# A change to a kernel

A Trainium2 kernel in raw Bass. Each change is traced through the code before it is run; then its result is given, and at the end why.

## The inputs

The reference program's inputs, by name, type and shape:

~~~text
x: float32 [4, 1024, 256]
ctx_1024: float32 [4, 77, 256]
mask_Bx1xSxS2_if1: int32 [4, 1, 1024, 77]
L0_attn_Wq: float32 [256, 256]
L0_attn_Wk: float32 [256, 256]
L0_attn_Wv: float32 [256, 256]
L0_attn_Wf1: float32 [256, 16]
L0_attn_Wf2: float32 [16, 256]
L0_attn_Wg: float32 [256, 16]
L0_attn_Wo1: float32 [256, 16]
L0_attn_Wo2: float32 [16, 256]
L0_attn_ln_w: float32 [256]
L0_attn_Wout: float32 [256, 256]
L0_xattn_Wq: float32 [256, 256]
L0_xattn_Wk: float32 [256, 256]
L0_xattn_Wv: float32 [256, 256]
L0_xattn_Wo: float32 [256, 256]
L0_xattn_bo: float32 [256]
L0_ffn_centroids: float32 [8, 256]
L0_ffn_routing_bias: float32 [8]
L0_ffn_Wfc_r: float32 [8, 1024, 256]
L0_ffn_Wproj_r: float32 [8, 256, 1024]
L0_ffn_Wfc_sh: float32 [2, 1024, 256]
L0_ffn_Wproj_sh: float32 [2, 256, 1024]
~~~

## The kernel

This version passes the check below. Parts that the changes do not touch are left out, as marked.

~~~python
from contextlib import ExitStack
import concourse.bass as bass
from concourse import mybir
F32 = mybir.dt.float32
I32 = mybir.dt.int32
ALU = mybir.AluOpType
ACT = mybir.ActivationFunctionType
AX = mybir.AxisListType
B, N, D = 4, 1024, 256
H, HD = 16, 16
SK = 77
NSH, NR, F = 2, 8, 1024
NE = NSH + NR
P = 128
KC = D // P
FG = F // P
W = B * P
TILES = N // P
QH = 4
HV, HC = 8, 4
CH = 2
NV = 2 * CH
NCH = 32
SB = CH * NCH
NSB = N // SB
R = P // SB
Q = P // NCH
# ... lines 28 to 33 stand in the diff
MAX_PASSES = W // P
LN_EPS = 1e-5
# ... lines 36 to 41 left out
MOVES = 2 * B
# ... lines 43 to 47 left out
EXPERTS = range(NE)
LATE = NE - 5
STEP = 8
ROUTE = 25
def decoder_layer(nc, x, xT, ctxT, mask, wkv, wqr, wf1, wf2, wg, wo1, wo2, ln_w, wout,
                  cqT, ckT, cvT, coT, cbo, centT, rbias, wfcT, wpT, out):
    with ExitStack() as ctx:
        def sb(name, shape, dt=F32):
            return ctx.enter_context(nc.sbuf_tensor(name, shape, dt))
        def sem(name):
            return ctx.enter_context(nc.semaphore(name))
        ident, twice = sb("ident", [P, P]), sb("twice", [P, P])
        before, ones = sb("before", [P, P]), sb("ones", [P, P])
# ... lines 61 to 66 left out
        w_kv = sb("w_kv", [P, KC, 2 * D])
        w_q = sb("w_q", [P, KC, D])
        w_f1 = sb("w_f1", [P, KC, HD])
        low_rank = sb("low_rank", [4 * HD + 1, D])
        w_f2, w_o2, c_bo = low_rank[0:HD], low_rank[2 * HD:3 * HD], low_rank[4 * HD:4 * HD + 1]
        w_g = sb("w_g", [P, KC, H])
        w_o1 = sb("w_o1", [P, KC, HD])
        w_out = sb("w_out", [P, KC, D])
        lnw = sb("lnw", [P, KC])
# ... lines 76 to 82 stand in the diff
        x1 = sb("x1", [P, B, D])
        xtf = sb("xtf", [P, KC, W])
        qT = sb("qT", [P, KC, W])
        imask = sb("imask", [P, B, SK], I32)
        cap = sb("cap", [P, B, SK])
        probs = sb("probs", [P, B, H, SK])
        least = sb("least", [P, B, H])
# ... lines 90 to 96 stand in the diff
        gate = sb("gate", [P, B, D])
        x2 = x1
        xo1T = qT[2 * HD:3 * HD, 0]
        o_rows = sb("o_rows", [P, B, D])
# ... lines 101 to 103 left out
        chosen = sb("chosen", [P, B + 1, NR])
# ... lines 105 to 110 left out
        first_row = sb("first_row", [P, NR])
        row_of = sb("row_of", [P, 2, B])
        rows = sb("rows", [P, 2, 2, B], I32)
# ... lines 114 to 120 stand in the diff
        hT = sb("hT", [P, FG // 2, W])
        hR = hT[:, 0:2].rearrange("p a (g n) -> p (a g) n", n=P)
        xg_rows = sb("xg_rows", [P, D])
        xg = sb("xg", [P, KC, P])
        y = sb("y", [P, D])
        y_back = sb("y_back", [P, 2, B, D])
# ... lines 127 to 134 stand in the diff
        beta = sb("beta", [P, CH, H])
        zp = sb("zp", [P, CH, D])
# ... lines 137 to 140 left out
        coef = sb("coef", [P, CH, H, NV])
# ... lines 142 to 150 left out
        osum = sb("osum", [P, NCH, CH, HV])
        otm = sb("otm", [P, CH, H, 2, HV])
        ps = ctx.enter_context(nc.psum_tensor("ps", [P, 8, 512], F32))
        in_rows = [nc.dram_tensor(f"in_rows{i}", (REGION * P, D), F32, kind="Internal").ap() for i in range(2)]
        out_rows = [nc.dram_tensor(f"out_rows{i}", (REGION * P, D), F32, kind="Internal").ap() for i in range(2)]
# ... lines 156 to 168 stand in the diff
         gelu_done, y_ps, y_sb, y_stored, y_complete, gathered, combined, rows_zeroed) = map(sem, """
            attn_w_in xattn_w_in ctx_in xt_in expert_in0 expert_in1 tile_in mask_in o_stored out_stored
# ... lines 171 to 177 stand in the diff
            y_complete gathered combined rows_zeroed""".split())
        expert_in, expert_used = (expert_in0, expert_in1), (expert_used0, expert_used1)
        ln_stats, ln_seen, ln_mv, ln_rstd, ln_out = ([sem(f"{what}{kind}") for kind in range(4)] for what in
                                                     ("stats", "stats_seen", "mv", "rstd", "norm"))
        LN_GATE, LN_1, LN_2, LN_3 = range(4)
# ... lines 183 to 189 left out
        def row(v):
            return v.rearrange("(a n) -> a n", a=1)
        def later(sb_at):
            return not isinstance(sb_at, int) or sb_at > 0
# ... lines 194 to 203 left out
        def _(sp):
# ... lines 205 to 223 left out
            def store_tile(m):
                sp.wait_ge(ln_out[LN_3], m * B + B)
                sp.dma_start(one(out, m).rearrange("m g b d -> g (m b) d"), y_out[:, :, :]).then_inc(out_stored, 16)
# ... lines 227 to 234 left out
            def period(p, m=None, f=None, load=None, bound=False, stored=None, ahead=R, stores=(None,) * R):
                def xt(j):
# ... lines 237 to 253 left out
                used(f, LATE + 3)
                used(f, LATE + 4)
                used(m, 0)
                if bound:
                    xt(1)
                used(m, 1)
                used(m, 2)
                if f is not None:
                    store_tile(f)
                used(m, 3)
                if bound:
                    if stored is not None:
                        store_tile(stored)
                    for e in EXPERTS[4:8]:
                        used(m, e)
                outputs(1)
                if not bound:
                    used(m, 4)
                elif m < TILES - 1:
                    used(m, 8)
                    used(m, 9)
            sp.sem_inc(o_stored, 1)
            sp.sem_inc(out_stored, 1)
            load_xt(0)
            for dst, src in ((w_f1, wf1), (w_g, wg), (w_kv, wkv), (w_q, wqr)):
                sp.dma_start(dst[:, :, :], chunked(src)).then_inc(attn_w_in, 16)
            sp.dma_start(w_f2, wf2).then_inc(attn_w_in, 16)
            for b in range(B):
                sp.dma_start(hT[:, 0:KC, b * SK:(b + 1) * SK], chunked(ctxT[b])).then_inc(ctx_in, 16)
            sp.dma_start(hT[:, 2].rearrange("p (c n) -> p c n", c=KC), chunked(ckT)).then_inc(ctx_in, 16)
            sp.dma_start(hT[:, 3].rearrange("p (c n) -> p c n", c=KC), chunked(cvT)).then_inc(ctx_in, 16)
            load_xt(1)
            load_tile(0)
            for dst, src in ((c_q[:, :, :], cqT), (c_o[:, :, :], coT), (cent[:, :, 0], centT), (cent[:, :, 1], centT), (w_o1[:, :, :], wo1), (w_out[:, :, :], wout)):
# ... lines 288 to 294 stand in the diff
            sp.wait_ge(pool_const, 1)
            for dst in (*in_rows, *out_rows):
                sp.dma_start(dst.rearrange("(p r) d -> p r d", p=P), o_rows[:, 0:1].to_broadcast([P, REGION, D])
# ... lines 298 to 305 left out
            period(8, 7, bound=True, stored=6, ahead=0)
            store_tile(7)
            sp.wait_ge(out_stored, 16 * TILES + 1)
# ... lines 309 to 333 stand in the diff
                        i = nc.tensor.transpose(ps[:, A0 + c, b * P:(b + 1) * P], src[:, b, c * P:(c + 1) * P], ident[:, :])
# ... lines 335 to 347 left out
            def project_rows(n):
                pe.wait_ge(ln_out[LN_GATE], n * B + B)
# ... lines 350 to 356 left out
            def queries(m):
                pe.wait_ge(ln_out[LN_1], m * B + B)
# ... lines 359 to 366 left out
            def scores(m):
                for b in range(B):
                    for two in range(2):
                        if b:
                            pe.wait_ge(sc_sb, m * (2 * B) + (2 * b + two - 1))
                        for half in range(2):
                            for j in range(2):
                                rows = slice(QK * HD * (2 * two + j), QK * HD * (2 * two + j + 1))
                                i = mm(ps[:, (UP, A0)[two] + j, half * QK * SK:(half + 1) * QK * SK],
                                       qT[rows, half, b * P:(b + 1) * P], keys[rows, half, b].rearrange("p h k -> p (h k)"),
# ... lines 377 to 383 stand in the diff
                        pe.wait_ge(eT_sb, m * (4 * B) + (nth - len(TURNED) + 1))
                    for h in range(QH):
                        i = nc.tensor.transpose(ps[0:SK, TURNED[nth % len(TURNED)], h * P:(h + 1) * P], probs[:, b, q * QH + h], ident[:, :])
                    i.then_inc(eT_ps, 1)
            def weigh_values(m, b):
                pe.wait_ge(eT_sb, m * (4 * B) + (4 * b + 4))
                for h in range(H):
                    rows = slice(h % 8 // 2 * 2 * HD, (h % 8 // 2 + 1) * 2 * HD)
                    i = mm(ps[rows, WEIGHED[h // 8], b * P:(b + 1) * P], vals[:, b, h], eT[0:SK, h], start=h % 2 == 0, stop=h % 2 == 1,
# ... lines 393 to 398 stand in the diff
                    o = ps[:, A0 + b // 2, (b % 2) * D:(b % 2 + 1) * D]
                    mm(o, ones[4 * HD:4 * HD + 1, :], c_bo, start=True, stop=False)
                    for c in range(KC):
                        i = mm(o, xtf[:, c, b * P:(b + 1) * P], c_o[:, c], start=False, stop=c == KC - 1)
                i.then_inc(wo_ps, 1)
            def router(m):
# ... lines 405 to 415 stand in the diff
                mm(count_ps, before[:, :], chosen[:, :, :].rearrange("g b e -> g (b e)"), start=True, stop=False)
                for b in range(B):
# ... lines 418 to 423 stand in the diff
                if e == 0:
                    pe.wait_ge(x2T_sb, m * 2 + 2)
                def up(g):
                    pe.wait_ge(sh_gelu, m * (2 * FG) + (e * FG + g + 1))
                    for c in range(KC):
                        ins = mm(ps[:, UP + g % 2, :], fc[:, par, c, g * P:(g + 1) * P], x2T[:, c],
                                 start=c == 0, stop=c == KC - 1)
                    ins.then_inc(sh_ps, 1)
                def down(g):
# ... lines 433 to 451 stand in the diff
                edges = [pe.value_load(bounds[0:1, e - NSH:e - NSH + 1], min_val=0, max_val=TILES * MAX_ALL)
# ... lines 453 to 461 left out
            def routed(m, e, lo, hi):
                par = e % 2
                pe.wait_ge(expert_in[par], m * (16 * NE) + 32 * (e // 2 + 1))
# ... lines 465 to 481 left out
                pe.wait_ge(y_ps, hi + 1)
                pe.sem_inc(expert_used[par], 1)
# ... lines 484 to 509 stand in the diff
                def start():
                    if bound:
# ... lines 512 to 518 stand in the diff
                def attend():
                    if m is not None:
                        banks_read(1)
# ... lines 522 to 524 left out
                def weigh():
# ... lines 526 to 528 left out
                    if m is not None:
# ... lines 530 to 544 stand in the diff
                    if bound and preps == Q:
# ... lines 546 to 552 stand in the diff
                    banks_read(3)
                    gate_rows(upcoming - FIRST_BOUND)
                if m is not None:
                    own = EXPERTS[NSH:] if bound else EXPERTS[NSH:LATE]
                    bounds_of = load_bounds(m, own)
                    first_rows(m, bounds_of[NSH][0])
# ... lines 559 to 575 stand in the diff
                    i = mm(ps[:, UP + half, 0:B * SK], hT[:, 2, c * D + half * P:c * D + (half + 1) * P], hT[:, c, 0:B * SK],
                           start=c == 0, stop=c == KC - 1)
                i.then_inc(ctx_k_ps, 1)
            for b in range(B):
                for c in range(KC):
                    i = mm(ps[0:SK, ACC + b // 2, (b % 2) * D:(b % 2 + 1) * D], hT[:, c, b * SK:(b + 1) * SK],
                           hT[:, 3, c * D:(c + 1) * D], start=c == 0, stop=c == KC - 1)
                i.then_inc(ctx_v_ps, 1)
            pe.wait_ge(xattn_w_in, 10 * 16)
# ... lines 585 to 593 left out
            period(8, 7, bound=True, preps=0)
# ... lines 595 to 614 stand in the diff
                    fn(dst[:, c], ps[:, A0 + c, :], ACT.Copy, scale=scale).then_inc(done, 1)
            def gate_rows(n):
                out_of_banks(xtf, gx_ps, gx_sb, n)
                act.wait_ge(xo1_ps, n + 1)
                fn(xo1T, ps[2 * HD:3 * HD, A0, :], ACT.Copy).then_inc(xo1_sb, 1)
                act.wait_ge(gate_ps, n + 1)
                fn(halves(gate[:, :, :]), ps[:, A0:A0 + 2, :], ACT.Sigmoid).then_inc(gate_sb, 1)
# ... lines 622 to 635 left out
            def exponentials(m, b):
                act.wait_ge(min_done, m * B + (b + 1))
                for h in range(H):
                    i = fn(probs[:, b, h], probs[:, b, h], ACT.Exp, bias=least[:, b, h:h + 1], scale=-1.0,
                           accum_out=weight_sum[:, b, h:h + 1])
                i.then_inc(exp_done, 1)
            def turn_weights(m, b):
                for q in range(H // QH):
                    nth = b * (H // QH) + q
# ... lines 645 to 663 stand in the diff
                fn(w_tok[:, m % 2, 1], rone[:, 4], ACT.Sigmoid, scale=-1.0).then_inc(w_done, 1)
            def shared(m, e, between=lambda: None):
                for g in range(FG):
                    act.wait_ge(sh_ps, m * (2 * FG) + (e * FG + g + 1))
                    fn(hT[:, g % 4], ps[:, UP + g % 2, :], ACT.Gelu).then_inc(sh_gelu, 1)
                    if g == 3:
                        between()
            def load_bounds(m, experts):
                act.wait_ge(bounds_done, m + 1)
                act.sem_inc(bounds_seen_act, 1)
# ... lines 674 to 678 left out
            def rows_turned(m, n):
                act.wait_ge(turn_ps, n)
                fn(xg[:, :, :].rearrange("p c n -> p (c n)"), ps[:, UP, 0:KC * P], ACT.Copy).then_inc(xg_sb, 1)
# ... lines 682 to 686 left out
            def routed_experts(m, experts, before=()):
                base, bounds_of = load_bounds(m, experts)
                if experts[0] == NSH:
                    first_rows(m, base)
                for i, e in enumerate(experts):
                    if i < len(before):
                        before[i]()
                    routed(m, e, base, *bounds_of[e])
                return bounds_of[experts[-1]][1]
            def routed(m, e, base, lo, hi):
                fn(tiny[:, :], tiny[:, :], ACT.Gelu).then_inc(warm, 1)
                with act.If(lo < hi), act.Fori(lo, hi) as n:
# ... lines 699 to 707 left out
                    act.wait_ge(y_stored, n * 16 + 1)
# ... lines 709 to 776 stand in the diff
                fn(w_out[:, c], w_out[:, c], ACT.Copy, scale=lnw[:, c:c + 1]).then_inc(wout_scaled, 1)
# ... lines 778 to 786 left out
        def _(pool):
# ... lines 788 to 793 left out
            def scatter(m, i):
                k, b = divmod(i, B)
# ... lines 796 to 804 stand in the diff
                    pool.wait_ge(y_complete, m + 1)
                    if m:
                        pool.wait_ge(combined, m * MOVES)
# ... lines 808 to 812 left out
            def preparations(sb_at):
# ... lines 814 to 820 left out
                def k_square():
                    pool.wait_ge(kv_sb, sb_at * CH + CH)
# ... lines 823 to 864 left out
            def prepare(sb_at, i, op):
                if i:
                    pool.wait_ge(prep_pool, prep_before(sb_at) + i)
                op().then_inc(prep_pool, 1)
            def steps(sb_at, keep, following=True, jobs=()):
                ops = list(enumerate(preparations(sb_at + 1))) if following else []
                first = PREP_FROM_SECOND if sb_at % R else PREP_FROM_KEPT if keep else PREP_FROM
                def output_terms(c):
                    pool.wait_ge(copied, (sb_at - KEEP) * NCH + (c + 1))
                    tt(oprod[:, c % 2], SE_out[:, c % 2].unsqueeze(1).to_broadcast([P, CH, HV, EH]),
                       rec_q[:, c].unsqueeze(2).to_broadcast([P, CH, HV, EH]), ALU.mult).then_inc(o_terms, 1)
# ... lines 876 to 887 left out
            def const(ins):
                nonlocal consts
                consts += 1
                ins.then_inc(pool_set, 1)
            def ordered():
                pool.wait_ge(pool_set, consts)
# ... lines 894 to 900 stand in the diff
                                     allow_small_or_imprecise_dtypes=True))
# ... lines 902 to 952 left out
        def _(dve):
            tt = nc.vector.tensor_tensor
            red = nc.vector.tensor_reduce
            def due(t, first, count, at_once=1):
                return [i for i in range(count) if first + i // at_once == t]
# ... lines 958 to 976 left out
            def caps(t, m):
                if t == 0:
                    dve.wait_ge(mask_in, m * 16 + 16)
                    nc.vector.tensor_scalar(cap[:, :, :], imask[:, :, :], 0.0, -HUGE, ALU.not_equal, ALU.mult).then_inc(cap_half, 1)
# ... lines 981 to 983 left out
            def bound_rows(t, n, at):
                for a in due(t, at["gated"], 2, 2):
                    dve.wait_ge(gate_sb, n + 1)
                    dve.wait_ge(o_stored, n * (R * CH * B * 16) + ((FIRST_BOUND * R + R - KEEP) * CH * B * 16 + 1))
                    tt(halves(att)[:, a], halves(o_rows[:, :, :])[:, a], halves(gate[:, :, :])[:, a], ALU.mult).then_inc(gated, 1)
                layer_norm(t, at[LN_GATE], LN_GATE, n, att, att, (gated, n * 2 + 2))
                add_banks(t, at["x_plus"], xin[:, :, :], (wout_ps, n + 1), x_plus)
            def minima(t, m, at):
                for i in due(t, at, 2 * B, 2):
                    b = i // 2
                    if i % 2 == 0:
                        dve.wait_ge(cap_done, m + 1)
                        dve.wait_ge(sc_sb, m * (2 * B) + (2 * b + 2))
                        tt(probs[:, b], probs[:, b], cap[:, b].unsqueeze(1).to_broadcast([P, H, SK]), ALU.max).then_inc(capped, 1)
# ... lines 998 to 1011 stand in the diff
                index = index8[:, :].unsqueeze(1).to_broadcast([P, B, NR])
# ... lines 1013 to 1015 left out
                def then(ins):
                    nonlocal n
                    n += 1
                    ins.then_inc(route, 1)
                def after():
                    dve.wait_ge(route, m * ROUTE + n)
# ... lines 1022 to 1076 left out
                    after()
                    copy(rows[:, m % 2], row_of[:, :, :]).then_inc(rows_done, 1)
# ... lines 1079 to 1084 stand in the diff
                    layer_norm(t, at[LN_1], LN_1, m, xin[:, :, :], x1[:, :, :], (x_plus, n * 2 + 2))
# ... lines 1086 to 1093 stand in the diff
                    if t == at["routing"] + lag:
                        routing(m, part)
            def combine(t, m, at):
                if t == at:
                    dve.wait_ge(acc_sb, m * 2 + 3)
                    dve.wait_ge(w_done, m * 2 + 2)
                    dve.wait_ge(gathered, (m + 1) * (MOVES * 16))
                    for k in range(2):
                        for b in range(B):
                            if k:
                                dve.wait_ge(combined, m * MOVES + b + 1)
                            nc.vector.scalar_tensor_tensor(y_out[:, b], y_back[:, k, b], w_tok[:, m % 2, k, b:b + 1], y_out[:, b],
                                                           ALU.mult, ALU.add).then_inc(combined, 1)
# ... lines 1107 to 1180 left out
            def last_outputs(sb_at):
# ... lines 1182 to 1185 left out
                for i in range(CH):
                    ins = nc.vector.transpose(otm[:, i].rearrange("p h a v -> p v (h a)"), osum[:, :, i].rearrange("p n v -> p v n"))
# ... lines 1188 to 1235 left out
            for t in range(2):
                combine(t, 7, 0)
# ... lines 1238 to 1245 stand in the diff
           L0_ffn_Wproj_sh):
# ... lines 1247 to 1269 left out
~~~

## The check

Each version is built for the chip and then run in the instruction-level simulator with its race detector on. The run must end, and the outputs must be finite and agree with the reference within bounds. A version can fail by a data race, a semaphore race, a deadlock, NaN or inf, wrong values, a read of memory that it has not written, or a refusal by the build. The simulator fills memory that was never written with NaN and refuses most reads of bytes that still belong to an earlier tile. The race detector takes semaphore waits and drains, with what follows from them, as order. Queue order serves between TensorE's matmuls and transposes, except in the row-tile case below; on another engine it does not order a compute instruction's write after an earlier compute instruction's read, whatever the distance. It also counts as data races, when nothing orders them, two engines on one PSUM bank and 32-partition quadrant, reads included; two matmuls from different row tiles of one tiling mode into one bank and quadrant; and two Pool instructions in which different Q7 cores both read or both write the same 16 partitions, the cores being counted from each operand's start partition. A wait on an engine's compute instruction covers its earlier compute instructions. Most reads of SBUF or PSUM bytes last written under another tensor's name are refused, padding included.

## Change 1, to the kernel above

~~~diff
--- before.py
+++ after.py
@@ -28,6 +28,7 @@
 O_FIRST = (3 * N - N) // 3
 KEEP = O_FIRST // SB
 FIRST_BOUND = O_FIRST // P
+SKIPPED = (O_FIRST - KEEP * SB) // CH
 RING = 2
 EH = HD + NV
 QK = 2
@@ -76,7 +77,7 @@
         c_q = sb("c_q", [P, KC, D])
         c_o = sb("c_o", [P, KC, D])
         cent = sb("cent", [P, KC, 2, NR])
-        r_bias = sb("r_bias", [1, 2, NR])
+        r_bias = sb("r_bias", [1, B, 2, NR])
         keys = sb("keys", [P, KC, B, QK, SK])
         vals = sb("vals", [SK, B, H, 2 * HD])
         xin = sb("xin", [P, B, D])
@@ -90,7 +91,7 @@
         eT = sb("eT", [P, H, P])
         att = eT[:, 0:B * D // P].rearrange("g h d -> g (h d)").rearrange("g (b d) -> g b d", b=B)
         weight_sum = sb("weight_sum", [P, B, H])
-        rden = sb("rden", [P, H])
+        rden = sb("rden", [P, B, H, HD])
         stats = sb("stats", [P, B, 6])
         mv = sb("mv", [P, B, 2])
         rstd = sb("rstd", [P, B])
@@ -114,7 +115,6 @@
         pass_base = sb("pass_base", [1, 1])
         edges = sb("edges", [1, NR + 1])
         bounds = sb("bounds", [1, NR + 1], I32)
-        x2f = sb("x2f", [P, B, D])
         x2T = xtf
         fc = sb("fc", [P, 2, KC, F])
         pj = sb("pj", [P, 2, FG, D])
@@ -127,8 +127,8 @@
         y_out = sb("y_out", [P, B, D])
         tiny = sb("tiny", [1, 1])
         xtp = sb("xtp", [P, KC, B, SB])
-        xf1T = sb("xf1T", [HD, P])
-        graw = sb("graw", [P, H])
+        xf1T = sb("xf1T", [HD, CH, P])
+        graw = sb("graw", [P, CH, H])
         vec = sb("vec", [P, CH, 5, D])
         fbuf = sb("fbuf", [P, CH, D])
         qbuf = sb("qbuf", [P, CH, D])
@@ -156,13 +156,14 @@
         ACC, UP, STATE, A0, A1, PRE = 0, 2, 4, 5, 6, 7
         TURNED = UP, UP + 1, A0
         WEIGHED = A1, PRE
+        LOW, KV = (PRE, UP + 1), (A0, A1)
         SE = ps[:, STATE, 0:RING * HV * EH].rearrange("p (r v e) -> p r v e", r=RING, v=HV)
         count_ps = ps[:, PRE, P + H + H:P + H + H + (B + 1) * NR]
         (attn_w_in, xattn_w_in, ctx_in, xt_in, expert_in0, expert_in1, tile_in, mask_in, o_stored, out_stored,
          pool_set, pool_const, dve_const, ctx_k_ps, ctx_v_ps, ctx_done, prep_a_ps, prep_b_ps, xf1_sb, fq_sb,
          kv_sb, sum_seen, prep_pool, block_laid, v_placed, step_done, decayed, copied, o_terms, o_sums, o_ready,
          cap_half, cap_done, x1T_ps, x1T_sb, q_ps, q_sb, sc_ps, sc_sb, capped, min_done, exp_done, eT_ps,
-         eT_sb, rden_done, shares_done, attT_ps, attT_sb, wo_ps, resid, x2T_ps, x2f_sb, x2T_sb, rt_ps, rt_sb,
+         eT_sb, rden_done, attT_ps, spread_ps, spread_sb, attT_sb, wo_ps, resid, x2T_ps, doubled, x2T_sb, rt_ps, rt_sb,
          route, w_done, picked, pos_ps, bounds_done, bounds_seen_pe, bounds_seen_act, gx_ps, gx_sb, xo1_ps,
          xo1_sb, gate_ps, gate_sb, gated, wout_scaled, gT_ps, gT_sb, wout_ps, x_plus, sh_ps, sh_gelu,
          expert_used0, expert_used1, acc_ps, acc_sb, warm, rows_done, scattered, xg_in, turn_ps, xg_sb, up_ps,
@@ -171,7 +172,7 @@
             pool_set pool_const dve_const ctx_k_ps ctx_v_ps ctx_done prep_a_ps prep_b_ps xf1_sb fq_sb kv_sb
             sum_seen prep_pool block_laid v_placed step_done decayed copied o_terms o_sums o_ready cap_half
             cap_done x1T_ps x1T_sb q_ps q_sb sc_ps sc_sb capped min_done exp_done eT_ps eT_sb rden_done
-            shares_done attT_ps attT_sb wo_ps resid x2T_ps x2f_sb x2T_sb rt_ps rt_sb route w_done picked
+            attT_ps spread_ps spread_sb attT_sb wo_ps resid x2T_ps doubled x2T_sb rt_ps rt_sb route w_done picked
             pos_ps bounds_done bounds_seen_pe bounds_seen_act gx_ps gx_sb xo1_ps xo1_sb gate_ps gate_sb
             gated wout_scaled gT_ps gT_sb wout_ps x_plus sh_ps sh_gelu expert_used0 expert_used1 acc_ps
             acc_sb warm rows_done scattered xg_in turn_ps xg_sb up_ps gelu_done y_ps y_sb y_stored
@@ -288,7 +289,7 @@
                 sp.dma_start(dst, chunked(src)).then_inc(xattn_w_in, 16)
             sp.dma_start(w_o2, wo2).then_inc(xattn_w_in, 16)
             sp.dma_start(c_bo, row(cbo)).then_inc(xattn_w_in, 16)
-            sp.dma_start(r_bias[:, 1], row(rbias)).then_inc(xattn_w_in, 16)
+            sp.dma_start(r_bias[:, :, 1], row(rbias).unsqueeze(1).to_broadcast([1, B, NR])).then_inc(xattn_w_in, 16)
             sp.dma_start(lnw[:, :], ln_w.rearrange("(c p) -> p c", p=P), allow_slow_non_contiguous=True).then_inc(xattn_w_in, 16)
             load_expert(0)
             load_expert(1)
@@ -309,25 +310,27 @@
         @block.tensor
         def _(pe):
             mm = nc.tensor.matmul
-            def prepare(sb_at, i):
-                at = sb_at * CH + i
-                xt = [xtp[:, c].rearrange("p b (n i) -> p i b n", i=CH)[:, i] for c in range(KC)]
-                if i == 0:
-                    pe.wait_ge(xt_in, sb_at * (16 * KC) + 16 * KC)
+            def prepare(sb_at):
+                at = sb_at * CH
+                xt = [[xtp[:, c].rearrange("p b (n i) -> p i b n", i=CH)[:, i] for c in range(KC)] for i in range(CH)]
+                pe.wait_ge(xt_in, sb_at * (16 * KC) + 16 * KC)
                 if later(at):
                     pe.wait_ge(kv_sb, at)
-                for c in range(KC):
-                    mm(ps[0:HD, PRE, 0:P], w_f1[:, c], xt[c], start=c == 0, stop=c == KC - 1)
-                for c in range(KC):
-                    ins = mm(ps[:, PRE, P:P + H], xt[c], w_g[:, c], start=c == 0, stop=c == KC - 1)
-                ins.then_inc(prep_a_ps, 1)
-                for c in range(KC):
-                    mm(ps[:, A0, :], xt[c], w_kv[:, c], start=c == 0, stop=c == KC - 1)
-                if isinstance(sb_at, int) and sb_at >= KEEP:
+                for i in range(CH):
                     for c in range(KC):
-                        mm(ps[:, A1, 0:D], xt[c], w_q[:, c], start=c == 0, stop=c == KC - 1)
-                pe.wait_ge(xf1_sb, at * 2 + 2)
-                mm(ps[:, PRE, D:2 * D], xf1T[:, :], w_f2, start=True, stop=True).then_inc(prep_b_ps, 1)
+                        mm(ps[0:HD, LOW[i], 0:P], w_f1[:, c], xt[i][c], start=c == 0, stop=c == KC - 1)
+                    for c in range(KC):
+                        ins = mm(ps[:, LOW[i], P:P + H], xt[i][c], w_g[:, c], start=c == 0, stop=c == KC - 1)
+                    ins.then_inc(prep_a_ps, 1)
+                for i in range(CH):
+                    for c in range(KC):
+                        mm(ps[:, KV[i], :], xt[i][c], w_kv[:, c], start=c == 0, stop=c == KC - 1)
+                    if isinstance(sb_at, int) and sb_at >= KEEP:
+                        for c in range(KC):
+                            mm(ps[:, UP, i * D:(i + 1) * D], xt[i][c], w_q[:, c], start=c == 0, stop=c == KC - 1)
+                for i in range(CH):
+                    pe.wait_ge(xf1_sb, (at + i) * 2 + 2)
+                    mm(ps[:, LOW[i], D:2 * D], xf1T[:, i], w_f2, start=True, stop=True).then_inc(prep_b_ps, 1)
             def turn(src, done):
                 for c in range(KC):
                     for b in range(B):
@@ -377,7 +380,7 @@
                                        start=True, stop=True, tile_position=(rows.start, 0))
                         i.then_inc(sc_ps, 1)
             def turn_weights(m, b):
-                pe.wait_ge(shares_done, m * B + (b + 1))
+                pe.wait_ge(exp_done, m * B + (b + 1))
                 for q in range(H // QH):
                     nth = b * (H // QH) + q
                     if nth >= len(TURNED):
@@ -393,6 +396,14 @@
                            tile_position=(0, rows.start))
                     if b == B - 1 and h % 8 == 7:
                         i.then_inc(attT_ps, 1)
+            def spread_sums(m):
+                pe.wait_ge(rden_done, m + 1)
+                pe.wait_ge(acc_sb, m * 2 + 1)
+                for c in range(KC):
+                    for b in range(B):
+                        i = nc.tensor.transpose(ps[:, ACC + c, b * P:(b + 1) * P],
+                                                rden[:, b, c * 8:(c + 1) * 8].rearrange("p h d -> p (h d)"), ident[:, :])
+                    i.then_inc(spread_ps, 1)
             def project(m):
                 pe.wait_ge(attT_sb, m * 2 + 2)
                 for b in range(B):
@@ -405,11 +416,12 @@
                 pe.wait_ge(ln_out[LN_2], m * B + B)
                 turn(x2, x2T_ps)
                 pe.wait_ge(x2T_sb, m * 2 + 2)
+                mm(ps[:, A0, 0:B * 2 * NR], ones[0:1, :], r_bias[:, :, :, :].rearrange("a b n e -> a (b n e)"), start=True, stop=False)
                 for b in range(B):
                     o = ps[:, A0, b * 2 * NR:(b + 1) * 2 * NR]
                     for c in range(KC):
-                        mm(o, x2T[:, c, b * P:(b + 1) * P], cent[:, c].rearrange("p n e -> p (n e)"), start=c == 0, stop=False)
-                    i = mm(o, ones[0:1, :], r_bias[:, :, :].rearrange("a n e -> a (n e)"), start=False, stop=True)
+                        i = mm(o, x2T[:, c, b * P:(b + 1) * P], cent[:, c].rearrange("p n e -> p (n e)"), start=False,
+                               stop=b == B - 1 and c == KC - 1)
                 i.then_inc(rt_ps, 1)
             def places(m):
                 pe.wait_ge(picked, m + 1)
@@ -418,6 +430,11 @@
                     i = mm(count_ps[:, (b + 1) * NR:(B + 1) * NR], ones[:, :],
                            chosen[:, b].unsqueeze(1).to_broadcast([P, B - b, NR]), start=False, stop=b == B - 1)
                 i.then_inc(pos_ps, 1)
+            def residual(m):
+                pe.wait_ge(acc_sb, m * 2 + 1)
+                for b in range(B):
+                    i = mm(ps[:, ACC + b // 2, (b % 2) * D:(b % 2 + 1) * D], twice[:, :], x2[:, b], start=b % 2 == 0, stop=False)
+                i.then_inc(doubled, 1)
             def shared(m, e, between=lambda: None):
                 par = e % 2
                 pe.wait_ge(expert_in[par], m * (16 * NE) + 32 * (e // 2 + 1))
@@ -433,19 +450,22 @@
                     pe.wait_ge(sh_gelu, m * (2 * FG) + (e * FG + g + 3))
                     for b in range(B):
                         ins = mm(ps[:, ACC + b // 2, (b % 2) * D:(b % 2 + 1) * D], hT[:, g % 4, b * P:(b + 1) * P], pj[:, par, g],
-                                 start=e == 0 and g == 0 and b % 2 == 0, stop=False)
+                                 start=False, stop=e == NSH - 1 and g == FG - 1 and b % 2 == 1)
                     return ins
                 for g in range(4):
                     up(g)
                 between()
                 if e == 0:
-                    pe.wait_ge(acc_sb, m * 2 + 1)
+                    residual(m)
                 for g in range(4):
                     down(g)
                     up(g + 4)
                 for g in range(4, FG):
                     ins = down(g)
                 ins.then_inc(expert_used[par], 1)
+                if e == NSH - 1:
+                    pe.wait_ge(expert_used[par], m * (NE // 2) + 1)
+                    pe.sem_inc(acc_ps, 1)
             def load_bounds(m, experts):
                 pe.wait_ge(bounds_done, m + 1)
                 pe.sem_inc(bounds_seen_pe, 1)
@@ -484,26 +504,20 @@
             def drained(m, hi):
                 pe.wait_ge(xg_sb, hi + (m + 1))
                 pe.wait_ge(y_sb, hi + 1)
-            def residual(m):
-                pe.wait_ge(x2f_sb, m + 1)
-                for b in range(B):
-                    i = mm(ps[:, ACC + b // 2, (b % 2) * D:(b % 2 + 1) * D], twice[:, :], x2f[:, b], start=False, stop=b % 2 == 1)
-                i.then_inc(acc_ps, 1)
             def last_experts(f, between):
                 bounds_of = load_bounds(f, EXPERTS[LATE:]) if f is not None else {}
                 for e, part in zip(EXPERTS[LATE:], between):
-                    if f is not None and e > LATE:
+                    if f is not None:
                         drained(f, bounds_of[e][0])
                     part()
                     if f is not None:
                         routed(f, e, *bounds_of[e])
                 if f is not None:
                     drained(f, bounds_of[NE - 1][1])
-                    residual(f)
             def period(p, m=None, f=None, bound=False, preps=Q, upcoming=None, begun=False, begin=False):
                 def prep(q):
                     if q < preps:
-                        prepare(p * R + (q // CH + 1), q % CH)
+                        prepare(p * R + (q // CH + 1))
                 def banks_read(q):
                     done = p * Q + (min(q, preps - 1) + CH + 1)
                     pe.wait_ge(kv_sb, min(done, NSB * CH) if isinstance(p, int) else done)
@@ -512,7 +526,6 @@
                         pe.wait_ge(gate_sb, m - FIRST_BOUND + 1)
                     if not begun:
                         prep(0)
-                        prep(1)
                     if bound:
                         banks_read(1)
                         project_rows(m - FIRST_BOUND)
@@ -530,15 +543,18 @@
                         for b in range(B):
                             turn_weights(m, b)
                             weigh_values(m, b)
-                        pe.wait_ge(attT_sb, m * 2 + 2)
-                    if not bound:
-                        prep(2)
-                        prep(3)
+                        spread_sums(m)
                 def finish():
                     if m is not None:
-                        banks_read(1 if bound else 3)
+                        banks_read(1)
                         project(m)
-                last_experts(f, (start, attend, weigh, finish, lambda: None))
+                def second():
+                    if not bound:
+                        if m is not None:
+                            pe.wait_ge(resid, m * 2 + 2)
+                        prep(2)
+                        banks_read(3)
+                last_experts(f, (start, attend, weigh, finish, second))
                 if m is not None:
                     router(m)
                     shared(m, 0, lambda: places(m))
@@ -546,7 +562,6 @@
                         pe.wait_ge(rt_sb, m + 1)
                         pe.wait_ge(route, m * ROUTE + ROUTE_PARTS[6])
                         prep(2)
-                        prep(3)
                         banks_read(3)
                     shared(m, 1)
                 if upcoming is not None and not bound:
@@ -559,17 +574,15 @@
                     for e in own:
                         if begin and e == own[-1]:
                             pe.wait_ge(route, m * ROUTE + ROUTE)
-                            for i in range(CH):
-                                prepare((p + 1) * R + 1, i)
+                            drained(m, bounds_of[e][0])
+                            prepare((p + 1) * R + 1)
                         routed(m, e, *bounds_of[e])
                 if bound:
                     drained(m, bounds_of[NE - 1][1])
-                    residual(m)
             pe.sem_inc(y_ps, 1)
             pe.wait_ge(pool_const, 1)
             pe.wait_ge(attn_w_in, 5 * 16)
-            for i in range(CH):
-                prepare(0, i)
+            prepare(0)
             pe.wait_ge(ctx_in, 6 * 16)
             for half in range(KC):
                 for c in range(KC):
@@ -595,20 +608,23 @@
         @block.scalar
         def _(act):
             fn = nc.scalar.activation
-            def prepare(sb_at, i):
-                at = sb_at * CH + i
-                act.wait_ge(prep_a_ps, at + 1)
-                fn(xf1T[:, :], ps[0:HD, PRE, 0:P], ACT.Copy).then_inc(xf1_sb, 1)
-                fn(graw[:, :], ps[:, PRE, P:P + H], ACT.Copy).then_inc(xf1_sb, 1)
-                act.wait_ge(xf1_sb, at * 2 + 2)
-                if i == 0 and later(sb_at):
+            def prepare(sb_at):
+                at = sb_at * CH
+                for i in range(CH):
+                    act.wait_ge(prep_a_ps, at + i + 1)
+                    fn(xf1T[:, i], ps[0:HD, LOW[i], 0:P], ACT.Copy).then_inc(xf1_sb, 1)
+                    fn(graw[:, i], ps[:, LOW[i], P:P + H], ACT.Copy).then_inc(xf1_sb, 1)
+                act.wait_ge(xf1_sb, at * 2 + 2 * CH)
+                if later(sb_at):
                     act.wait_ge(block_laid, laid_before(sb_at))
-                fn(beta[:, i], graw[:, :], ACT.Sigmoid).then_inc(fq_sb, 1)
-                act.wait_ge(prep_b_ps, at + 1)
-                fn(fbuf[:, i], ps[:, PRE, D:2 * D], ACT.Sigmoid).then_inc(fq_sb, 1)
+                fn(beta[:, :, :], graw[:, :, :], ACT.Sigmoid).then_inc(fq_sb, 1)
+                for i in range(CH):
+                    act.wait_ge(prep_b_ps, at + i + 1)
+                    fn(fbuf[:, i], ps[:, LOW[i], D:2 * D], ACT.Sigmoid).then_inc(fq_sb, 1)
                 if isinstance(sb_at, int) and sb_at >= KEEP:
-                    fn(qbuf[:, i], ps[:, A1, 0:D], ACT.Silu).then_inc(fq_sb, 1)
-                fn(vec[:, i, K_COL:V_COL + 1].rearrange("p c d -> p (c d)"), ps[:, A0, :], ACT.Silu).then_inc(kv_sb, 1)
+                    fn(qbuf[:, :, :].rearrange("p i d -> p (i d)"), ps[:, UP, 0:CH * D], ACT.Silu).then_inc(fq_sb, 1)
+                for i in range(CH):
+                    fn(vec[:, i, K_COL:V_COL + 1].rearrange("p c d -> p (c d)"), ps[:, KV[i], :], ACT.Silu).then_inc(kv_sb, 1)
             def out_of_banks(dst, ready, done, m, scale=1.0):
                 for c in range(KC):
                     act.wait_ge(ready, m * 2 + (c + 1))
@@ -645,19 +661,14 @@
                     act.wait_ge(eT_ps, m * (4 * B) + (nth + 1))
                     fn(eT[0:SK, q * QH:(q + 1) * QH].rearrange("k h g -> k (h g)"), ps[0:SK, TURNED[nth % len(TURNED)], :], ACT.Copy
                        ).then_inc(eT_sb, 1)
-            def weighed(m):
+            def spread_sums(m):
                 for c in range(KC):
-                    act.wait_ge(attT_ps, m * 2 + (c + 1))
-                    fn(xtf[:, c], ps[:, WEIGHED[c], :], ACT.Copy).then_inc(attT_sb, 1)
+                    act.wait_ge(spread_ps, m * 2 + (c + 1))
+                    fn(xtf[:, c], ps[:, ACC + c, :], ACT.Copy).then_inc(spread_sb, 1)
             def router(m):
                 out_of_banks(x2T, x2T_ps, x2T_sb, m)
                 act.wait_ge(rt_ps, m + 1)
                 fn(rt[:, :, :].rearrange("g b e -> g (b e)"), ps[:, A0, 0:B * 2 * NR], ACT.Sigmoid).then_inc(rt_sb, 1)
-                act.wait_ge(ln_out[LN_2], m * B + B)
-                if m:
-                    act.wait_ge(scattered, m * (MOVES * 16))
-                fn(x2f[:, :, :].rearrange("g b d -> g (b d)"), x2[:, :, :].rearrange("g b d -> g (b d)"), ACT.Copy
-                   ).then_inc(x2f_sb, 1)
             def weights(m):
                 act.wait_ge(route, m * ROUTE + 14)
                 fn(w_tok[:, m % 2, 0], rone[:, 4], ACT.Sigmoid).then_inc(w_done, 1)
@@ -709,68 +720,70 @@
                     fn(y[:, :], ps[:, UP + 1, 0:D], ACT.Copy).then_inc(y_sb, 1)
                     act.wait_ge(y_sb, n + 2)
                     act.dma_start(out_rows[m % 2][bass.ds(at * P, P)], y[:, :]).then_inc(y_stored, 16)
-            def sums(m, hi):
+            def sums(m):
                 act.wait_ge(acc_ps, m + 1)
                 act.wait_ge(out_stored, m * 16 + 1)
                 for a in range(2):
                     fn(halves(y_out[:, :, :])[:, a], ps[:, ACC + a, :], ACT.Copy).then_inc(acc_sb, 1)
+            def all_stored(hi):
                 act.wait_ge(y_stored, hi * 16 + 1)
                 act.sem_inc(y_complete, 1)
             def last_experts(f, between):
                 if f is not None:
-                    sums(f, routed_experts(f, EXPERTS[LATE:], between))
+                    all_stored(routed_experts(f, EXPERTS[LATE:], between))
                 else:
                     for part in between:
                         part()
             def period(p, m=None, f=None, bound=False, preps=Q, upcoming=None, begun=False, begin=False):
                 def prep(q):
                     if q < preps:
-                        prepare(p * R + (q // CH + 1), q % CH)
+                        prepare(p * R + (q // CH + 1))
                 def start():
                     if not begun:
                         prep(0)
-                        prep(1)
                     if bound:
                         project_rows(m - FIRST_BOUND)
                 def attend():
                     if m is not None:
                         queries(m)
                         scores(m)
+                        if not bound:
+                            exponentials(m, 0)
                 def weigh():
                     if bound and upcoming is not None:
                         gate_rows(upcoming - FIRST_BOUND)
                     if m is not None:
-                        exponentials(m, 0)
+                        if bound:
+                            exponentials(m, 0)
                         for b in range(B):
                             if b + 1 < B:
                                 exponentials(m, b + 1)
                             turn_weights(m, b)
-                        weighed(m)
+                        spread_sums(m)
+                def second():
                     if not bound:
                         prep(2)
-                        prep(3)
-                last_experts(f, (start, attend, weigh, lambda: None, lambda: None))
+                last_experts(f, (start, attend, weigh, lambda: None, second))
                 if m is not None:
                     router(m)
                     shared(m, 0, lambda: weights(m))
                     if bound:
                         prep(2)
-                        prep(3)
                     shared(m, 1)
+                    sums(m)
                 if upcoming is not None and not bound:
                     gate_rows(upcoming - FIRST_BOUND)
                 if m is not None:
                     own = EXPERTS[NSH:] if bound else EXPERTS[NSH:LATE]
-                    ahead = [lambda: None] * (len(own) - 1) + [lambda: [prepare((p + 1) * R + 1, i) for i in range(CH)]]
+                    ahead = [lambda: None] * (len(own) - 1) + [lambda: prepare((p + 1) * R + 1)]
                     hi = routed_experts(m, own, ahead if begin else ())
                 if bound:
-                    sums(m, hi)
+                    all_stored(hi)
             act.sem_inc(sh_gelu, 2)
             act.sem_inc(acc_sb, 1)
             act.sem_inc(y_sb, 1)
             act.sem_inc(y_stored, 1)
-            for i in range(CH):
-                prepare(0, i)
+            prepare(0)
             act.wait_ge(pool_const, 1)
             act.wait_ge(xattn_w_in, 10 * 16)
             for c in range(KC):
@@ -796,9 +809,8 @@
                 if i == 0:
                     pool.wait_ge(rows_zeroed, 4 * 16)
                     pool.wait_ge(rows_done, m + 1)
-                    pool.wait_ge(x2f_sb, m + 1)
                 nc.gpsimd.indirect_dma_start(in_rows[m % 2], bass.IndirectOffsetOnAxis(ap=rows[:, m % 2, k, b:b + 1], axis=0),
-                                             x2f[:, b], None).then_inc(scattered, 16)
+                                             x2[:, b], None).then_inc(scattered, 16)
             def gather(m, i):
                 k, b = divmod(i, B)
                 if i == 0:
@@ -894,7 +906,7 @@
             memset, select = nc.gpsimd.memset, nc.gpsimd.affine_select
             for dst, value in ((ident[:, :], 0.0), (twice[:, :], 0.0), (before[:, :], 1.0), (ones[:, :], 1.0), (head_mask[:, :], 1.0),
                                (lower[:, :, :], 1.0), (neg_half[:, :], -0.5), (neg_one[:, :], -1.0), (ln_eps[:, :], LN_EPS),
-                               (o_rows[:, :, :], 0.0), (r_bias[:, 0], 0.0), (chosen[:, B], 0.0), (tiny[:, :], 0.0), (osum[:, :, :, :], 0.0), (coef[:, :, :, :], 0.0)):
+                               (o_rows[:, :, :], 0.0), (r_bias[:, :, 0], 0.0), (chosen[:, B], 0.0), (tiny[:, :], 0.0), (osum[:, :, :, :], 0.0), (coef[:, :, :, :], 0.0)):
                 const(memset(dst, value))
             for dst, step, n, base in ((index8[:, :], 1, NR, -NR), (pass_at[:, :], P, MAX_PASSES, 0)):
                 const(nc.gpsimd.iota(dst, pattern=[[step, n]], base=base, channel_multiplier=0,
@@ -998,14 +1010,15 @@
                     else:
                         dve.wait_ge(capped, m * B + (b + 1))
                         red(least[:, b], probs[:, b], AX.X, ALU.min).then_inc(min_done, 1)
-            def shares(t, m, b, at):
+            def divisors(t, m, at):
                 if t == at:
-                    dve.wait_ge(exp_done, m * B + (b + 1))
-                    if b:
-                        dve.wait_ge(shares_done, m * B + b)
-                    nc.vector.reciprocal(rden[:, :], weight_sum[:, b]).then_inc(rden_done, 1)
-                    dve.wait_ge(rden_done, m * B + (b + 1))
-                    tt(probs[:, b], probs[:, b], rden[:, :].unsqueeze(2).to_broadcast([P, H, SK]), ALU.mult).then_inc(shares_done, 1)
+                    dve.wait_ge(exp_done, m * B + B)
+                    nc.vector.reciprocal(rden[:, :, :, :], weight_sum[:, :, :].unsqueeze(3).to_broadcast([P, B, H, HD])).then_inc(rden_done, 1)
+            def divided(t, m, at):
+                for c in due(t, at, KC, KC):
+                    dve.wait_ge(attT_ps, m * 2 + (c + 1))
+                    dve.wait_ge(spread_sb, m * 2 + (c + 1))
+                    tt(xtf[:, c], ps[:, WEIGHED[c], :], xtf[:, c], ALU.mult).then_inc(attT_sb, 1)
             def routing(m, part):
                 raw_s, biased = rt[:, :, 0:NR], rt[:, :, NR:2 * NR]
                 wide = lambda i: rone[:, i].unsqueeze(2).to_broadcast([P, B, NR])
@@ -1079,6 +1092,9 @@
                 assert n == ROUTE_PARTS[part + 1]
             def attention_after(t, m, bound, at):
                 caps(t, m)
+                if m and t == at[LN_1] + 1:
+                    dve.wait_ge(scattered, m * (MOVES * 16))
+                    dve.wait_ge(doubled, m)
                 if bound:
                     n = m - FIRST_BOUND
                     bound_rows(t, n, at)
@@ -1086,8 +1102,8 @@
                 else:
                     layer_norm(t, at[LN_1], LN_1, m, xin[:, :, :], x1[:, :, :], (tile_in, m * 16 + 16))
                 minima(t, m, at["minima"])
-                for b in range(B):
-                    shares(t, m, b, at["shares"][b])
+                divisors(t, m, at["divisors"])
+                divided(t, m, at["divided"])
                 add_banks(t, at["resid"], x1[:, :, :], (wo_ps, m + 1), resid)
                 layer_norm(t, at[LN_2], LN_2, m, x1[:, :, :], x2[:, :, :], (resid, m * 2 + 2))
                 for part, lag in enumerate(ROUTE_LAGS):
@@ -1238,8 +1254,8 @@
                 last_norm(t, 7, 0)
 ROUTE_PARTS = 0, 1, 5, 7, 11, 14, 22, ROUTE
 ROUTE_LAGS = 0, 0, 1, 1, 2, 10, 11
-FREE_AT = {1: 1, "minima": 33, "shares": (42, 44, 46, 49), "resid": 73, 2: 73, "routing": 84, "gather": 86, "scatter": 97, "combine": 106, 3: 107}
-BOUND_AT = {"gated": 3, 0: 3, "x_plus": 9, 1: 9, "minima": 17, "shares": (24, 26, 28, 31), "resid": 41, 2: 41, "routing": 52, "gather": 14, "scatter": 65, "combine": 34, 3: 35}
+FREE_AT = {1: 1, "minima": 24, "divisors": 44, "divided": 48, "resid": 62, 2: 62, "routing": 82, "gather": 84, "scatter": 95, "combine": 104, 3: 105}
+BOUND_AT = {"gated": 3, 0: 3, "x_plus": 9, 1: 9, "minima": 17, "divisors": 31, "divided": 33, "resid": 38, 2: 38, "routing": 49, "gather": 14, "scatter": 62, "combine": 34, 3: 35}
 def kernel(x, ctx_1024, mask_Bx1xSxS2_if1, L0_attn_Wq, L0_attn_Wk, L0_attn_Wv, L0_attn_Wf1, L0_attn_Wf2, L0_attn_Wg,
            L0_attn_Wo1, L0_attn_Wo2, L0_attn_ln_w, L0_attn_Wout, L0_xattn_Wq, L0_xattn_Wk, L0_xattn_Wv, L0_xattn_Wo,
            L0_xattn_bo, L0_ffn_centroids, L0_ffn_routing_bias, L0_ffn_Wfc_r, L0_ffn_Wproj_r, L0_ffn_Wfc_sh,
~~~

### Trace

1. Hunks in order.
- `SKIPPED` is a new constant.
- `r_bias` grows to [1,B,2,NR]; `rden` to [P,B,H,HD]; `xf1T` and `graw` gain CH.
- `x2f` goes (4 KiB per partition).
- Banks: `LOW = (PRE, UP+1)`, `KV = (A0, A1)`.
- Semaphores: `shares_done`, `x2f_sb` out; `spread_ps`, `spread_sb`, `doubled` in.
- SP: the `r_bias` load broadcasts over B. No other SP line changes.
- PE: `prepare` does a whole superblock; `turn_weights` waits on `exp_done`; new `spread_sums` in the ACC banks; the router bias becomes one matmul; `residual` moves into `shared(m, 0)` and reads `x2`; `acc_ps` rises after expert 1; `second` is a new fifth part.
- ACT: batched `prepare`; `spread_sums` replaces `weighed`; the `x2f` copy is gone; `sums` splits into `sums(m)` and `all_stored(hi)`, with `sums(m)` now after `shared(m, 1)`.
- Pool: scatter reads `x2`; the memset slice follows `r_bias`.
- DVE: `divisors` and `divided` replace `shares`; waits on `scattered` and `doubled`; new step tables.

2. Space. `x2f` frees 4*256*4 = 4096 bytes. `rden` grows from 64 to 4096 bytes, 4032 more; `xf1T` adds 512, `graw` 64, `r_bias` 192. The net is about 0.7 KiB. The full total cannot be formed from the printed lines.

3. Is the superblock `prepare` safe in its banks? For `sb_at = 0`, PE fills PRE and UP+1 (low rank, gate) and A0, A1 (k, v). The next call waits `kv_sb >= sb_at*2`. ACT issues `kv_sb` last, and a wait on an ACT instruction covers its earlier reads of PRE, UP+1 and UP. `banks_read(3)` gives p*4+6, which equals 2*(2p+3), the count after superblock 2p+2. UP+1 is also the routed experts' output bank, and `drained` now runs before every part and before the `begin` prepare. The banks hold. `fq_sb` now rises 3 or 4 times per superblock instead of 4 or 6; no wait on it is printed, so nothing is concluded there.

4. Do the spread denominators land right? `rden[:, b, 8c:8c+8]` is [128 tokens, 8*16]; its transpose puts head h at row 16*(h%8)+d. `weigh_values` writes rows `h%8//2*32` with the padded `vals`, which fits the same rows if the padding is by parity (its fill is left out). ACC is free under `acc_sb >= m*2+1`: an initial 1 plus 2 per tile. `divided` waits for `attT_ps` and `spread_sb`, reads one PSUM operand and one SBUF operand, and increments `attT_sb`; `project` waits `attT_sb >= m*2+2` before writing A1. Legal, since the Trainium skill allows a VectorE instruction one tensor from PSUM.

5. Can transposes of the weights hit unread scores? PE waits `exp_done`. If ACT performs the evacuation that its `scores(m)` name suggests, `exponentials(m, 0)` follows all of it on ACT. The body is left out.

6. Accumulator bits. `residual` has `start=b % 2 == 0`. For b=0 the bank's bits clear and columns 0:256 are written; b=1 finds clear bits and overwrites 256:512; `down` then adds with `start=False`. The Trainium skill describes exactly that clearing over the bank, so the sum is kept. The router's A0 works alike: the bias matmul covers all 64 columns with start, then `cent` adds.

7. `acc_ps`. For e=1, par=1: each tile raises `expert_used[1]` five times (e=1,3,5,7,9), so m*5+1 is the expert-1 increment on PE. That wait is met by the `down` matmul. No trouble.

8. `x2` reuse. `x2 = x1`, so the next tile's LN_1 output must wait for scatter and residual: `dve.wait_ge(scattered, m * (MOVES * 16))` and `dve.wait_ge(doubled, m)` at `at[LN_1] + 1`. Whether the norm writes before that step is in left-out lines.

9. Moved `sums(m)`. What does it wait for, and who supplies it? ACT, in `period`: `shared(m, 1)`, `sums(m)`, then `routed_experts(m, own, ...)` with own = experts 2,3,4. Inside: `act.wait_ge(out_stored, m * 16 + 1)`. SP starts with `sp.sem_inc(out_stored, 1)` and adds 16 per stored tile.
- m=0: needs 1; met at once.
- m=1: needs 17, so `store_tile(0)` must have completed.

10. When does SP issue `store_tile(0)`? In the period with m=1, f=0 its order is `used(f, LATE + 3)`, `used(f, LATE + 4)`, `used(m, 0)`, `used(m, 1)`, `used(m, 2)`, and only then `store_tile(f)`. The body of `used` is left out, so its meaning has to come from its calls. At the end of a bound period stands `elif m < TILES - 1: used(m, 8); used(m, 9)`: the last tile needs no call for 8 and 9, since no later tile's experts 0 and 1 remain to load. So `used(m, e)` waits until expert e is used and refills its slot with e+2. `used(1, 2)` therefore needs PE's `expert_used[0]` increment at the end of `routed(1, 2)`.

11. Can PE finish `routed(1, 2)` while ACT sits in `sums(1)`? PE's `routed` ends with `pe.wait_ge(y_ps, hi + 1)` before `pe.sem_inc(expert_used[par], 1)`. With any rows for expert 2, its passes need turned rows (`xg_sb`, raised by ACT's `rows_turned`) and the Gelu, and both are in ACT's `routed_experts`, after `sums(1)`. Two choices for 512 tokens over 8 experts leave expert 2 with rows in any ordinary input. The circle is:
- ACT `sums(1)` waits for `out_stored` 17;
- SP's store waits behind `used(1, 2)`;
- that waits for PE `routed(1, 2)`;
- that waits for ACT after `sums(1)`.

12. Could another path break it? Before the change `sums(f, ...)` ran in the next period after the last experts and asked for the tile before f, stored a period earlier. Now the request is for f itself, in the period that stores it. No other line printed stores tile 0. The bound periods with a `stored` tile repeat it: `store_tile(stored)` stands after `used(m, 3)`, and for m=7, stored=6, ACT needs 7*16+1 before expert 2. The DVE combine at t=104 is not what blocks; SP's in-order position is.

13. Remaining places. Scatter reads `x2` after `rows_done`, a DVE instruction later than LN_2's output, so the dropped `x2f_sb` wait is replaced. `weight_sum` for the next tile is rewritten only after `min_done`, which DVE issues after `divisors`. The `r_bias` memset and DMA touch different slices.

14. Forecast: the one fault that follows from printed lines is the circular wait of steps 9 to 12, met in the first period with m=1 on every schedule. The left-out norm lines leave some doubt about an earlier race, but nothing printed shows one. The run is expected to stop in a deadlock.

Verdict before the run: it deadlocks (chance of passing: 6 in 100).

### Result

The version failed with a data race.

~~~text
PsumBankConflict: PSUM bank conflict (core 0): Activation READ(ps) and the earlier PE WRITE(ps) both use PSUM bank 3, partitions 0-31, and nothing orders them: the earlier instruction is PE instruction #18 and engine Activation is only synchronized with PE instructions through #14.
Prior Instruction I-492 :  PE Matmult out=[dt.float32@ps_set+1536:[[4096, 128], [1, 308]]] in=[dt.float32@hT_set+512:[[2048, 128], [1, 308]], dt.float32@hT_set+1408:[[2048, 128], [1, 128]]] start_tensor_calc=False stop_tensor_calc=True tile_size=(128, 128) tile_position=(0, 0)  update:S[ctx_k_ps]++1
Current Instruction I-8874 : ACT Activation wait:S[prep_b_ps]>=2 out=[dt.float32@fbuf_set+256:[[512, 128], [1, 256]]] in=[dt.float32@ps_set+1792:[[4096, 128], [1, 256]], 0, 1, 0] func=ActivationFunctionType.Sigmoid  update:S[fq_sb]++1
~~~

## Trying a fix

ACT's Sigmoid into `fbuf[:, 1]` (`prep_b_ps` >= 2, superblock 0) reads bank 3; PE's context-key matmul, instruction #18, writes columns 0:308 there. ACT is synchronized with PE only through #14. `LOW = (PRE, UP + 1)` moved chunk 1's low-rank results into bank 3, but after `prepare(0)` PE waits only for `ctx_in` before writing `UP + half`. Waiting for `kv_sb` >= CH covers every ACT read of that superblock without giving up the batching; ACT's `prepare(0)` needs nothing later from PE. Steps 9 to 12 found a second, independent fault: `sums(m)` precedes the routed passes on which `store_tile(m - 1)` depends through SP. Moving `sums(m)` behind `routed_experts(m, own, ...)` lets SP pass experts 2 and 3 first, and still empties ACC before the next tile.

~~~diff
--- before.py
+++ after.py
@@ -585,4 +585,5 @@
             prepare(0)
             pe.wait_ge(ctx_in, 6 * 16)
+            pe.wait_ge(kv_sb, CH)
             for half in range(KC):
                 for c in range(KC):
@@ -771,5 +772,4 @@
                         prep(2)
                     shared(m, 1)
-                    sums(m)
                 if upcoming is not None and not bound:
                     gate_rows(upcoming - FIRST_BOUND)
@@ -778,4 +778,5 @@
                     ahead = [lambda: None] * (len(own) - 1) + [lambda: prepare((p + 1) * R + 1)]
                     hi = routed_experts(m, own, ahead if begin else ())
+                    sums(m)
                 if bound:
                     all_stored(hi)
~~~

The `kv_sb` wait orders both context-key writes after all ACT reads of superblock 0. The moved `sums(m)` opens the storage circle, and its three counts per tile pair stay unchanged because each tile still raises `acc_sb` twice. The main doubt is the handover from context keys to superblock 1 in bank 3: it likely rests on a left-out `ctx_done` wait. Left-out norm steps leave further risk. Chance of passing: 66 in 100.

The patched version failed with a data race.

~~~text
PsumBankConflict: PSUM bank conflict (core 0): Activation READ(ps) and the earlier PE WRITE(ps) both use PSUM bank 3, partitions 0-31, and nothing orders them: the earlier instruction is PE instruction #523 and engine Activation is only synchronized with PE instructions through #514. Two engines may not access one 2048-byte PSUM bank within the same 32-partition quadrant at the same time, reads included and whether or not their bytes overlap (here partitions 0-127 on PE and 0-127 on Activation): the bank is one single-ported RAM per partition and the hardware does not arbitrate. On trn2 the NEFF runs to completion and NRT reports TRAINIUM_NC_ERROR_TYPE_PSUM_COLLISION (NRT_EXEC_COMPLETED_WITH_ERR, code 1004), a colliding read can return corrupted data and a colliding Activation or DVE write is mostly dropped; measured for every pairing of a PE write, an Activation read or write and a DVE read or write in one block, clean across quadrants and across banks. Order the two with a semaphore wait, or put them on different banks. (neuron-cc's scheduler fences such pairs, in a pass concourse 
~~~

### A second try, on top of the first

The first race, at #18, is gone; its patch fell short, because the same slip shows at a later prepare. The message is cut before it names the instructions, so the place is inferred: PE write #523, ACT ordered only through #514, bank 3 = `UP + 1`. By a count of matmuls, #514 lies near the close of a `prepare`, with a routed pass next. After `start()` of a period with `f`, and after the `begin` prepare, PE enters `routed` with no `kv_sb` wait. ACT may still read `ps[:, LOW[1], D:2 * D]`, while the pass writes bank 3 (`y` leaves by `UP + 1`; its matmuls are left out). `banks_read` comes only later. One wait for `at + CH` ending `prepare` covers both places and superblock 0, so the earlier special wait goes.

~~~diff
--- before.py
+++ after.py
@@ -332,4 +332,5 @@
                     pe.wait_ge(xf1_sb, (at + i) * 2 + 2)
                     mm(ps[:, LOW[i], D:2 * D], xf1T[:, i], w_f2, start=True, stop=True).then_inc(prep_b_ps, 1)
+                pe.wait_ge(kv_sb, at + CH)
             def turn(src, done):
                 for c in range(KC):
@@ -585,5 +586,4 @@
             prepare(0)
             pe.wait_ge(ctx_in, 6 * 16)
-            pe.wait_ge(kv_sb, CH)
             for half in range(KC):
                 for c in range(KC):
~~~

`kv_sb` rises CH times per superblock and last on ACT, so `at + CH` orders every ACT read of the prepare banks before any following PE write. ACT finishes its own `prepare` before the matching routed pass and needs no later PE work for it, so a new circle is unlikely. The inferred place, the left-out `laid_before` and norm bodies, and faults hidden behind this one are the remaining doubts. Chance of passing: 70 in 100.

The patched version passed the check.

The run confirms the patched version, which was not run on a chip. The wait in `prepare` cures the races and keeps the batching, but PE no longer overlaps its next work with ACT's reads. Where `banks_read` follows, it is redundant: bound periods have `banks_read(1)` inside `start()`, so after `start()` try 2's "comes only later" holds for the unbound ones with `f`. That the second race lay where an expert follows a `prepare` rests on a cut message and left-out lines. The `sums` move, untested alone, empties ACC later; `acc_sb` is 1 plus 2 per tile, not "three counts per tile pair".

## Why change 1 failed

The deciding rule, two engines on one PSUM bank and quadrant with nothing ordering them, is in the check's description and in the Trainium skill's PSUM page. The passing kernel kept `prepare` in PRE, A0 and A1, which neither the context key block writes nor, as far as the printed lines show, a routed pass. By that page a chip would be harmed if the accesses overlap in time; columns 256 to 307 could also be overwritten before the first race's read.

The trace in hindsight. Step 3 went wrong. It says "The next call waits `kv_sb >= sb_at*2`" and concludes "The banks hold", having checked UP+1 against the next `prepare` and against experts that ran earlier. After `prepare(0)` the next user is the context key block, printed between `pe.wait_ge(ctx_in, 6 * 16)` and `ctx_k_ps`. Its `drained` argument covers only a `prepare` that follows an expert; an expert that follows a `prepare` needs a wait on ACT's reads as well. Step 14's "nothing printed shows one" is therefore false.

The circular wait of steps 9 to 12 follows from the printed order of `sums(m)`, `used(m, 2)` and `store_tile(f)`, with `used` read from its calls, but no run reached it: a race stopped the version first, and the first try had already moved `sums(m)`. In the patched version `sums(m)` follows the period's own experts, so SP can pass `used(m, 2)` and store the earlier tile without it.

The bank-clearing and semaphore counts of steps 6 and 7 hold on recount.

To carry over. When a result moves to another PSUM bank, list every access to that bank in program order, one-time setup code included, and find, for every two engines that touch the same 32-partition quadrant of it, in both directions and reads against reads included, the wait or chain of waits that puts the later access after the earlier one.
